# A change to a kernel

A Trainium2 kernel in raw Bass. Each change is traced through the code before it is run; then its result is given, and at the end why.

## The inputs

From the reference program:

~~~python
kernel_name = 'mk_recurrent_d2_jaxref_r8_8e7c6c'
~~~

The reference program's inputs, by name, type and shape:

~~~text
L0_attn_x: float32 [1, 2048, 128]
L0_attn_Wq: float32 [128, 128]
L0_attn_bq: float32 [128]
L0_attn_Wk: float32 [128, 128]
L0_attn_bk: float32 [128]
L0_attn_Wv: float32 [128, 128]
L0_attn_bv: float32 [128]
L0_ffn_Wqkv: float32 [384, 128]
L0_ffn_bqkv: float32 [384]
L0_ffn_Wo: float32 [128, 128]
L0_ffn_bo: float32 [128]
L0_ffn_g1: float32 [128]
L0_ffn_be1: float32 [128]
L0_ffn_g2: float32 [128]
L0_ffn_be2: float32 [128]
L0_ffn_Wg: float32 [8, 128]
L0_ffn_W1: float32 [8, 128, 512]
L0_ffn_b1: float32 [8, 512]
L0_ffn_W2: float32 [8, 512, 128]
L0_ffn_b2: float32 [8, 128]
L1_attn_W_qkv: float32 [128, 384]
L1_attn_W_out: float32 [128, 128]
L1_ffn_g1: float32 [128]
L1_ffn_g2: float32 [128]
L1_ffn_Wq: float32 [128, 128]
L1_ffn_Wkc: float32 [32, 128]
L1_ffn_Wvc: float32 [32, 128]
L1_ffn_Wo: float32 [128, 128]
L1_ffn_Wr: float32 [8, 128]
L1_ffn_expert_bias: float32 [8]
L1_ffn_sW1: float32 [128, 128]
L1_ffn_sW2: float32 [128, 128]
L1_ffn_sW3: float32 [128, 128]
L1_ffn_eW1: float32 [8, 128, 128]
L1_ffn_eW2: float32 [8, 128, 128]
L1_ffn_eW3: float32 [8, 128, 128]
~~~

## The kernel

This version passes the check below. Parts that the changes do not touch are left out, as marked.

~~~python
import math
from contextlib import ExitStack
import concourse.bass as bass
from concourse import mybir
P = 128
T = 2048
NT = T // P
D = 128
F32 = mybir.dt.float32
F32R = mybir.dt.float32r
BF16 = mybir.dt.bfloat16
I32 = mybir.dt.int32
# ... lines 13 to 22 left out
NEG = -1.0e30
CS = 64
NC = T // CS
H1 = 16
# ... lines 27 to 33 stand in the diff
HM = 4
DM = D // HM
SCM = float(DM) ** -0.5
R_ROWS = 3 * DM
# ... lines 38 to 73 left out
EARLY = 9
TG = 4
NG = NT // TG
# ... lines 77 to 81 left out
    def take(self, *shape):
        words = 1
        for d in shape:
            words *= d
        assert self.at + words <= self.size, (self.at, words, self.size)
        a = self.tensor[:, self.at:self.at + words]
        self.at += words
        names = "abcd"[:len(shape)]
        if len(shape) == 1:
            return a
        return a.rearrange(f"p ({' '.join(names)}) -> p {' '.join(names)}", **dict(zip(names, shape)))
class Link:
    def __init__(self, engine, sem):
        self.engine, self.sem, self.n = engine, sem, 0
    def mark(self, ins):
        self.n += 1
        ins.then_inc(self.sem, 1)
# ... lines 99 to 125 left out
def cuts(sizes):
    at, found = 0, []
    for n in sizes:
        found.append((at, at + n))
        at += n
    return found
def bass_recurrent_two_layers(nc, A, out):
    with ExitStack() as ctx:
        def sb(name, shape, dt=F32):
            return ctx.enter_context(nc.sbuf_tensor(name, shape, dt))
        def sem(name):
            return ctx.enter_context(nc.semaphore(name))
        ps = ctx.enter_context(nc.psum_tensor("ps", [P, 8, 512], F32))
        slots_in = nc.dram_tensor("slots_in", [WINDOWS * P, D], F32, kind="Internal").ap()
        slots_out = nc.dram_tensor("slots_out", [WINDOWS * P, D], F32, kind="Internal").ap()
        chunk_sums = nc.dram_tensor("chunk_sums", [NC, 2 * D], F32, kind="Internal").ap()
        region = Region(sb("region", [P, REGION]), REGION)
# ... lines 143 to 150 left out
        s0 = sb("s0", [P, NT, D])
# ... lines 152 to 159 left out
        b2_row = region.take(E0, D)
        ident = sb("ident", [P, P])
        ones = sb("ones", [P, P])
        before = sb("before", [P, P])
# ... lines 164 to 170 stand in the diff
        pair_ones = sb("pair_ones", [P, VZ])
        stats = sb("stats", [P, NT, 6])
        mv = sb("mv", [P, NT, 2])
        vare = sb("vare", [P, NT])
# ... lines 175 to 186 left out
        base = sb("base", [P, E0])
# ... lines 188 to 220 left out
        each_group = [slice(TG * g, TG * (g + 1)) for g in range(NG)]
        region.reset()
        sm = region.take(2, H1, CS)
        p1T = region.take(H1 // 2, P)
        q1T = region.take(T)
# ... lines 226 to 232 stand in the diff
        mx1 = region.take(2, H1)
        rden = region.take(2 * P)
        kraw = region.take(512)
        region.reset(16384)
        qkv = region.take(NT, D + 2 * DM)
# ... lines 238 to 248 left out
        rsm = region.take(HM)
        region.reset(6144)
        pm = region.take(HELD, 2 * HM * P)
        qmr = sb("qmr", [P, 4, HM * P], F32R)
# ... lines 253 to 258 stand in the diff
        lg1 = region.take(NT, E1)
        rw = region.take(NT, E1)
        mrow = region.take(NT)
# ... lines 262 to 276 left out
        halves = [slice(NT - TG, NT - TG // 2), slice(NT - TG // 2, NT)]
# ... lines 278 to 280 left out
        s_x = [sem(f"s_x{g}") for g in range(NG)]
# ... lines 282 to 295 left out
        o_done = sem("o_done"); og_ready = sem("og_ready"); og_stored = sem("og_stored")
        gathered = [sem(f"gathered{g}") for g in range(NG)]
        s_out = sem("s_out"); fin_ready = sem("fin_ready")
# ... lines 299 to 306 stand in the diff
        s1_filled = sem("s1_filled"); s1_ready = sem("s1_ready"); omT_filled = sem("omT_filled"); omT_ready = sem("omT_ready")
        mo_filled = sem("mo_filled"); x2_ready = sem("x2_ready"); nxT_filled = sem("nxT_filled"); nxT_ready = sem("nxT_ready")
        lg_filled = sem("lg_filled"); lg_ready = sem("lg_ready"); rpow_ready = sem("rpow_ready"); euler_ready = sem("euler_ready")
# ... lines 310 to 319 left out
        def window_experts(engine, i):
            _, e = nc.values_load_multi_w_load_instructions(
# ... lines 322 to 325 left out
        scores_of = lambda i: ps[:, 4 + (2 * (i % 2) if i < small else 0):8, :].rearrange("p b c -> p (b c)")[:, 0:(i + 1) * P]
# ... lines 327 to 331 left out
        def bank(n):
            return ps[:, n, :]
        small = NT // 2
        early_order = [("mha", g) for g in range(NG)]
# ... lines 336 to 338 left out
        early_order += [("v", 0), ("v", 1), ("v", 2), ("router", 0), ("norm", 3), ("ranks", 0), ("v", 3), ("scores", 0), ("scores", 1)]
        for i in range(EARLY):
            if i + 2 < EARLY:
                early_order.append(("scores", i + 2))
            early_order.append(("values", i))
            if i == 0:
                early_order.append(("slots", 0))
            if i == 2:
                early_order.append(("windows", 0))
        after = {EARLY + 1: [("added", 0), ("added", 1)],
# ... lines 349 to 355 stand in the diff
            late_order.append(("values", i))
            if i == EARLY + 4:
                late_order += [("gate", 0), ("gated", 0)]
            if i + 2 < NT:
                late_order.append(("scores", i + 2))
            late_order += after.get(i, [])
        attention_fill = {stage: NG + n for n, stage in enumerate(
            b for b in early_order + late_order if b[0] in ("values", "mha", "turn_y", "ranks"))}
        D_FILLS = dict(zip(
            ("xnT", "attention"),
            (a for a, _ in cuts([4, len(attention_fill)]))))
        A_FILLS = dict(zip(("proj", "turn"), (a for a, _ in cuts([16, sum(i // 4 + 1 for i in range(NT))]))))
        beside = {0: [("turn1", 1)], 1: [("k1", 1), ("q1", 1), ("expand", 1), ("gated", 3)],
                  2: [("v1", 1), ("turn1", 2)],
                  3: [("turn1", 3), ("qkv", 0), ("qkv", 1)], 4: [("k1", 2), ("q1", 2), ("expand", 2), ("split", 0), ("xsum", 0)],
                  5: [("qkv", 2), ("qkv", 3)], 6: [("v1", 2), ("kaT", 0), ("split", 1)], 7: [("qkv", 4), ("qkv", 5)],
                  8: [("k1", 3), ("q1", 3), ("expand", 3), ("cum", 0), ("split", 2)],
                  9: [("kaT", 1), ("qkv", 6), ("product", 0), ("product", 1)],
                  10: [("v1", 3), ("qkv", 7)],                  11: [("kaT", 2), ("cross", 0), ("product", 2), ("split", 3), ("query_tile", 0), ("query_tile", 1)],
                  12: [("cross", 1), ("query", 0), ("product", 3), ("weighted", 0)],
                  13: [("kaT", 3), ("cross", 2), ("weighted", 1), ("added1", 0)],
                  14: [("cross", 3), ("query", 1), ("weighted", 2), ("added1", 1)], 15: [("weighted", 3), ("added1", 2)]}
        chunk_order = []
# ... lines 379 to 404 stand in the diff
        drains = dict(turn1=1, k1=1, q1=1, v1=2, qkv=1, kaT=1, cum=1, cross=1, query=1)
        fills = [("turn1", 0), ("q1", 0), ("v1", 0)] + [b for b in chunk_order if b[0] in drains]
        fill_of = {b: n for n, b in enumerate(fills)}
        drained_before, drained_by = {}, {}
        for n, b in enumerate(fills):
            drained_before[b] = drained_by[fills[n - 1]] if n else 0
# ... lines 411 to 417 stand in the diff
        def _(sp):
            for g, r in enumerate(each_group):
                sp.dma_start(x[:, r, :], A["x"].rearrange("(t p) d -> p t d", p=P)[:, r, :]).then_inc(s_x[g], 16)
# ... lines 421 to 425 left out
            sp.dma_start(slots_in.rearrange("(w p) d -> p w d", p=P),
                         zeros[:, :].unsqueeze(1).broadcast_to([P, WINDOWS, D])).then_inc(s_zeroed, 16)
# ... lines 428 to 459 left out
        def _(pool):
# ... lines 461 to 467 left out
            link.mark(pool.affine_select(out=ident[:, :], in_=ident[:, :], compare_op=ALU.not_equal, fill=1.0,
                                         base=0, pattern=[[-1, P]], channel_multiplier=1))
            link.mark(pool.affine_select(out=before[:, :], in_=before[:, :], compare_op=ALU.is_gt, fill=0.0,
                                         base=0, pattern=[[1, P]], channel_multiplier=-1))
            link.mark(pool.affine_select(out=causal[:, :], in_=causal[:, :], compare_op=ALU.is_ge, fill=NEG,
                                         base=0, pattern=[[-1, P]], channel_multiplier=1))
# ... lines 474 to 476 left out
            link.mark(pool.iota(wstart[:, :, :], pattern=[[P, WINDOWS], [0, E0]], base=0, channel_multiplier=0,
# ... lines 478 to 480 left out
            def inverse_deviation(n, g, eps):
# ... lines 482 to 486 left out
                else:
                    link(pool.tensor_tensor(rstd[:, r], vare[:, r], mhalf[:, r], ALU.pow))
                    link(pool.tensor_tensor(shift[:, r], mv[:, r, 0], rstd[:, r], ALU.mult))
                    pool.tensor_scalar(shift[:, r], shift[:, r], -1.0, None, ALU.mult).then_inc(rstd_ready[n], 1)
            def inverse_root(n, g, eps):
                r = each_group[g]
                pool.wait_ge(var_ready[n], TG * (g + 1))
                link(pool.tensor_tensor(msq[:, r], mv[:, r, 0], mv[:, r, 0], ALU.mult))
# ... lines 495 to 497 left out
            for g in range(NG):
                inverse_deviation(0, g, 1e-5)
            pool.wait_ge(s_w0, 48)
            pool.tensor_scalar(bq_col[:, :], cols0[:, 2:3], float(D) ** -0.5, None, ALU.mult).then_inc(bq_ready, 1)
# ... lines 502 to 511 left out
            for g in range(1, NG):
                inverse_deviation(1, g, 1e-5)
            pool.wait_ge(slot_ready, 1)
            pool.wait_ge(y_ready, NT)
            pool.wait_ge(s_zeroed, 16)
            for t in range(NT):
                pool.indirect_dma_start(out=slots_in[:, :], out_offset=bass.IndirectOffsetOnAxis(ap=slot[:, t:t + 1], axis=0),
# ... lines 519 to 525 stand in the diff
                link.mark(pool.memset(pair_ones[CS * h:CS * (h + 1), h * D1:(h + 1) * D1], 1.0))
                link.mark(pool.memset(pair_ones[CS * h:CS * (h + 1), 4 * D1 + h * D1:4 * D1 + (h + 1) * D1], 1.0))
            link.wait()
            link.mark(pool.tensor_copy(ident_b[:, :], ident[:, :]))
            blocks = head_blocks[:, :].rearrange("p (h d) -> p h d", d=D1)
            link(pool.affine_select(out=blocks, in_=blocks, compare_op=ALU.is_ge, fill=0.0,
                                    base=0, pattern=[[-D1, H1], [0, D1]], channel_multiplier=1))
            link(pool.affine_select(out=blocks, in_=blocks, compare_op=ALU.is_ge, fill=0.0,
                                    base=D1 - 1, pattern=[[D1, H1], [0, D1]], channel_multiplier=-1))
            for c in range(2):
# ... lines 536 to 547 stand in the diff
            pool.wait_ge(og_stored, 16 * GROUPS)
            def gather(g):
                for t in range(TG * g, TG * (g + 1)):
                    pool.indirect_dma_start(out=moe[:, t, :], out_offset=None, in_=slots_out[:, :],
                                            in_offset=bass.IndirectOffsetOnAxis(ap=slot[:, t:t + 1], axis=0)).then_inc(gathered[g], 16)
            for g in range(NG):
                gather(g)
            pool.wait_ge(s_w1, 80)
            pool.tensor_scalar(wmq, wmq, rg1_col, None, ALU.mult).then_inc(wmq_ready, 1)
            pool.memset(vz[:, :, :, :], 0.0).then_inc(zeros_ready, 1)
            for g in range(NG):
                inverse_deviation(2, g, 1e-5)
            def rows_weighted(g):
                r = each_group[g]
                pool.wait_ge(z_ready, g + 1)
                pool.wait_ge(d_drained, attention_fill["values", TG * g + TG - 1] + 1)
                pool.tensor_tensor(s0[:, r, :], s0[:, r, :], moe[:, r, :], ALU.mult).then_inc(zs_ready, 1)
            def normalised(g):
                pool.wait_ge(rstd_ready[3], g + 1)
                for t in range(TG * g, TG * (g + 1)):
                    pool.tensor_scalar(xn[:, t, :], x[:, t, :], rstd[:, t:t + 1], shift[:, t:t + 1], ALU.mult, ALU.add).then_inc(xn0_ready, 1)
# ... lines 569 to 571 left out
            normalised(0)
            rows_weighted(2)
            inverse_deviation(3, 1, 1e-5)
            inverse_deviation(3, 2, 1e-5)
# ... lines 576 to 586 stand in the diff
                kv = qkv[:, r, D:D + DM]
                pool.wait_ge(high_ready, g + 1)
                pool.tensor_copy(ka[:, r, 2 * DM:3 * DM], ka[:, r, 0:DM]).then_inc(ka_ready, 1)
                pool.tensor_tensor(ka[:, r, DM:2 * DM].bitcast(F32R), kv, ka[:, r, 0:DM], ALU.subtract).then_inc(ka_ready, 1)
            def cross_product(g):
                pool.wait_ge(f_drained, max(drained_by["cum", 0], drained_by["q1", g]))
                if g >= 2:
                    pool.wait_ge(f_filled, fill_of["cross", g - 2] + 1)
                pool.tensor_tensor(qk[:, g % 2, :].rearrange("p (c s) -> p c s", s=CS),
                                   q1T[:, tokens(g)].rearrange("p (c s) -> p c s", s=CS),
                                   cums[:, 0, GC * g:GC * (g + 1)].unsqueeze(2).broadcast_to([P, GC, CS]), ALU.mult).then_inc(qk_ready, 1)
# ... lines 598 to 604 left out
            def cross_weighted(g):
                pool.wait_ge(f_drained, drained_by["cross", g])
                c_ = crossT[:, tokens(g)].rearrange("p (c s) -> p c s", s=CS)
                v_ = cums[:, 1, GC * g:GC * (g + 1)].unsqueeze(2).broadcast_to([P, GC, CS])
                pool.tensor_tensor(c_, c_, v_, ALU.mult).then_inc(cv_ready, 1)
                pool.wait_ge(cv_ready, 2 * g + 1)
                pool.tensor_tensor(c_, c_, v_, ALU.add).then_inc(cv_ready, 1)
            def second_roots(groups):
                r = slice(TG * groups[0], TG * (groups[-1] + 1))
                pool.wait_ge(rstd_ready[3], groups[-1] + 1)
                link(pool.tensor_tensor(msq[:, r], mv[:, r, 1], rstd[:, r], ALU.mult))
                link(pool.tensor_tensor(msq[:, r], msq[:, r], rstd[:, r], ALU.mult))
                link(pool.tensor_scalar(msq[:, r], msq[:, r], 1e-6, None, ALU.add))
                pool.tensor_tensor(rstdq[:, r], msq[:, r], mhalf[:, r], ALU.pow).then_inc(rstdq_ready, 1)
            def rows_normalised(g):
# ... lines 620 to 622 left out
                pool.wait_ge(x1_ready, NG)
                link(pool.memset(ka[:, :, R_ROWS:M_ROWS], 1.0))
            second_roots((0, 1, 2))
            steps = dict(gated=rows_normalised, expand=expand_keys, split=split_keys, product=cross_product, weighted=cross_weighted, added1=cross_added)
            for stage, i in chunk_order:
# ... lines 628 to 652 left out
            def shared_divided(i):
                pool.wait_ge(om_read, OSTEPS * i + 2)
                dst = at(om, i).rearrange("p (h d) -> p h d", h=HM)
                pool.tensor_tensor(dst, ol[:, :, :], rsm[:, :].unsqueeze(2).broadcast_to([P, HM, DM]), ALU.mult).then_inc(om_ready, 1)
# ... lines 657 to 691 left out
            def finish(n, some):
                pool.wait_ge(g1_ready, n + 1)
                pool.tensor_tensor(y[:, some, :], y[:, some, :], s0[:, some, :], ALU.mult).then_inc(prod_ready, 1)
# ... lines 695 to 702 left out
        def _(dve):
# ... lines 704 to 742 left out
            def router(_):
                dve.wait_ge(logits_filled, NG)
# ... lines 745 to 750 left out
                dve.tensor_tensor(onehot[:, :, :].rearrange("p e t -> p t e"), down_e[:, :, :],
                                  best[:, :].unsqueeze(2).broadcast_to([P, NT, E0]), ALU.is_equal).then_inc(onehot_ready, 1)
# ... lines 753 to 777 left out
            def row_max(i):
# ... lines 779 to 791 left out
            def attention_out(i):
# ... lines 793 to 798 left out
                dve.scalar_tensor_tensor(out=s0[:, i, :], in0=bank(k % 2)[:, 0:D], scalar=rinv[:, i:i + 1], in1=bv_row,
                                         op0=ALU.mult, op1=ALU.add).then_inc(d_drained, 1)
            def turned_y(g):
                k = attention_fill["turn_y", g]
                dve.wait_ge(d_filled, k + 1)
                dve.tensor_scalar(yT[:, 512 * g:512 * (g + 1)], bank(k % 2), cols0[:, 3:4], cols0[:, 4:5], ALU.mult, ALU.add).then_inc(d_drained, 1)
            steps = dict(scores=row_max, values=attention_out, mha=residual, norm=norm, turn_y=turned_y, router=router, ranks=places, slots=slots, windows=windows)
# ... lines 806 to 815 left out
            def mix(i, first=False, more=True):
# ... lines 817 to 823 left out
                if more:
# ... lines 825 to 835 left out
            mix(GROUPS - 1, more=False)
            def experts_added(g):
# ... lines 838 to 841 left out
            def gate_inputs(g):
                r = each_group[g]
                dve.wait_ge(zn_ready, TG * (g + 1))
                link(dve.tensor_tensor(moe[:, r, :], moe[:, r, :], rows(g2_row, TG), ALU.mult))
                dve.tensor_tensor(moe[:, r, :], moe[:, r, :], rows(be2_row, TG), ALU.add).then_inc(z_ready, 1)
            def gated(g):
# ... lines 848 to 850 left out
                link(dve.scalar_tensor_tensor(out=moe[:, r, :], in0=gt[:, r, :], scalar=1.0, in1=s0[:, r, :],
                                              op0=ALU.add, op1=ALU.mult))
                dve.scalar_tensor_tensor(out=x[:, r, :], in0=moe[:, r, :], scalar=0.5, in1=x[:, r, :],
                                         op0=ALU.mult, op1=ALU.add).then_inc(x1_ready, 1)
                dve.wait_ge(x1_ready, g + 1)
                variances(3, g, x)
            def drain1(stage, g, dst, src):
                dve.wait_ge(f_filled, fill_of[stage, g] + 1)
# ... lines 859 to 864 stand in the diff
                if g >= 2:
                    dve.wait_ge(pv_done, TG * (g - 1))
                else:
# ... lines 868 to 874 stand in the diff
            def high_keys(g):
                r = each_group[g]
                dve.wait_ge(f_drained, drained_by["qkv", 2 * g + 1])
                dve.tensor_copy(ka[:, r, 0:DM].bitcast(F32R), qkv[:, r, D:D + DM]).then_inc(high_ready, 1)
            def keys_turned(g):
                drain1("kaT", g, kr[0:M_ROWS, tokens(g)], bank(1)[0:M_ROWS, :]).then_inc(f_drained, 1)
            def chunk_sums(_):
                dve.wait_ge(f_drained, drained_by["turn1", 3])
                link(dve.tensor_reduce(xsum[:, :], xnT[:, :].rearrange("p (c s) -> p c s", s=CS), AX.X, ALU.add))
                link(dve.tensor_scalar(xsum[:, :], xsum[:, :], 1.0 / CS, None, ALU.mult))
                link(dve.tensor_tensor_scan(xcum[:, :], ones[:, 0:NC], xsum[:, :], 0.0, ALU.mult, ALU.add))
                dve.tensor_tensor(xcum[:, :], xcum[:, :], xsum[:, :], ALU.subtract).then_inc(xsum_ready, 1)
            def cumulated(_):
                dve.wait_ge(f_filled, fill_of["cum", 0] + 1)
                link.mark(dve.tensor_copy(cums[:, 0, :], bank(1)[:, 0:NC]))
                link(dve.tensor_scalar(cums[:, 1, :], bank(1)[:, NC:2 * NC], 0.25, None, ALU.mult))
                dve.sem_inc(f_drained, 1)
            def scores_of1(i):
                b = 4 + 2 * (i % 2)
                return ps[:, b:b + 2, :].rearrange("p b (h s) -> p (b h) s", s=CS)
            def chunk_max(i):
                dve.wait_ge(s_done, i + 1)
                dve.tensor_reduce(mx1[:, i % 2, :], scores_of1(i), AX.X, ALU.max).then_inc(mx1_ready, 1)
            def chunk_difference(i):
                dve.wait_ge(mx1_ready, i + 1)
                if i >= 2:
                    dve.wait_ge(p_turned, i - 1)
                dve.tensor_tensor(sm[:, i % 2, :, :], scores_of1(i), mx1[:, i % 2, :].unsqueeze(2).broadcast_to([P, H1, CS]),
                                  ALU.subtract).then_inc(s_read, 1)
            def chunk_out(i):
# ... lines 905 to 910 left out
                dve.tensor_tensor(o1T[:, (i - 1) * P:(i + 1) * P], parts[:, 0, :], rden[:, :], ALU.mult).then_inc(n_ready, 1)
# ... lines 912 to 936 left out
            def shared_divided(i):
                dve.wait_ge(om_read, OSTEPS * i + 2)
                dst = at(om, i).rearrange("p (h d) -> p h d", h=HM)
                dve.tensor_tensor(dst, ol[:, :, :], rsm[:, :].unsqueeze(2).broadcast_to([P, HM, DM]), ALU.mult).then_inc(om_ready, 1)
# ... lines 941 to 945 left out
            steps = dict(gated=gated, turn1=turned1, q1=queries1, v1=values1, split=high_keys, kaT=keys_turned, xsum=chunk_sums, cum=cumulated,
                         chunk_max=chunk_max, chunk_difference=chunk_difference, chunk_out=chunk_out,
# ... lines 948 to 967 left out
            def logits1(g):
                dve.wait_ge(lg_filled, g + 1)
                dve.tensor_tensor(lg1[:, each_group[g], :], bank(7)[:, 0:TG * E1].rearrange("p (t e) -> p t e", t=TG),
                                  eb_row[:, :].unsqueeze(1).broadcast_to([P, TG, E1]), ALU.add).then_inc(lg_ready, 1)
# ... lines 972 to 1040 left out
            def expert_rows(j, e):
# ... lines 1042 to 1046 left out
                dve.tensor_tensor(h1T[:, n_ % 2, :], sg[:, n_ % 2, :], bank(2 * (n_ % 2) + 1), ALU.mult).then_inc(h1T_ready, 1)
            def add_expert(j, e):
# ... lines 1049 to 1051 left out
                for t in range(q_):
# ... lines 1053 to 1056 left out
                    dve.scalar_tensor_tensor(out=a_, in0=bank(4 + n_ % 2)[:, t * P:(t + 1) * P], scalar=c_, in1=a_,
                                             op0=ALU.mult, op1=ALU.add).then_inc(e_read, 1)
# ... lines 1059 to 1119 left out
        def _(act):
            act.preload_act_table(ACT.Exp)
            def projected(n, g):
# ... lines 1123 to 1125 left out
                if n == 2:
                    act.wait_ge(bq_ready, 1)
                    act.activation(dst[n][:, 512 * g:512 * (g + 1)], bank(2 + k % 2), ACT.Identity,
                                   bias=bq_col[:, :], scale=float(D) ** -0.5).then_inc(a_drained, 1)
                elif n < 2:
                    act.activation(dst[n][:, 512 * g:512 * (g + 1)], bank(2 + k % 2), ACT.Identity,
                                   bias=cols0[:, n:n + 1], scale=1.0).then_inc(a_drained, 1)
                else:
                    act.activation(v[:, 4 * g:4 * g + 4, :].rearrange("p t d -> p (t d)"), bank(2 + k % 2),
                                   ACT.Copy).then_inc(a_drained, 1)
            def rows_turned(g):
                k = D_FILLS["xnT"] + g
                act.wait_ge(d_filled, k + 1)
                act.activation(xnT[:, 512 * g:512 * (g + 1)], bank(k % 2), ACT.Copy).then_inc(d_drained, 1)
            def normalise(n, g, src, dst, ready):
                act.wait_ge(rstd_ready[n], g + 1)
                for t in range(TG * g, TG * (g + 1)):
                    act.activation(dst[:, t, :], src[:, t, :], ACT.Identity, bias=shift[:, t:t + 1],
                                   scale=rstd[:, t:t + 1]).then_inc(ready, 1)
# ... lines 1145 to 1163 left out
            def turned(i, blocks):
                for b in blocks:
# ... lines 1166 to 1168 left out
                    act.activation(probT[:, k % 2, 0:n], bank(2 + k % 2)[:, 0:n], ACT.Copy).then_inc(a_drained, 1)
                    turn[0] += 1
            waiting = []
            def score(i):
                waiting.extend(pieces_of(i))
                if i < 2 or i == EARLY:
# ... lines 1175 to 1185 left out
            steps = dict(scores=score, values=value, yn=lambda g: normalise(1, g, y, y, yn_ready), k=lambda g: projected(1, g),
                         q=lambda g: projected(2, g), v=lambda g: projected(3, g))
            for stage, i in early_order:
                if stage in steps:
                    steps[stage](i)
# ... lines 1191 to 1200 left out
            def weights_copied(i):
                e = window_experts(mybir.EngineType.Activation, i)
                for b in range(GROUP):
                    act.activation(w1s[:, b, :], w1[:, e[b], :], ACT.Copy).then_inc(w1s_ready, 1)
# ... lines 1205 to 1210 left out
                odd_windows(i)
            act.wait_ge(o_done, GROUPS * 2)
            def first_keys(heads):
                act.wait_ge(mask_ready, 1)
# ... lines 1215 to 1224 stand in the diff
                    act.wait_ge(k4_ready, g)
                act.activation(kraw[:, :], bank(1), ACT.Copy).then_inc(f_drained, 1)
            def values1(g):
                act.wait_ge(f_filled, fill_of["v1", g] + 1)
# ... lines 1229 to 1232 left out
                act.activation(vz[0:CS, g % 2, :, :].rearrange("p n (x h d) -> p n x h d", x=3, h=2)[:, :, 0:3:2, 0, :],
                               bank(fill_bank("v1", g))[0:CS, :].rearrange("p (n e d) -> p n e d", e=2, d=D1), ACT.Copy).then_inc(f_drained, 1)
            def gate(g):
                r = each_group[g]
                act.wait_ge(z_ready, g + 1)
                act.activation(gt[:, r, :], moe[:, r, :], ACT.Tanh, scale=0.5).then_inc(g_ready, 1)
            def late_value(i):
                if i < NT - 1:
                    value(i)
                    return
# ... lines 1243 to 1249 stand in the diff
            for stage, i in late_order:
                if stage in steps:
                    steps[stage](i)
            def projected1(u):
                W3 = D + 2 * DM
                act.wait_ge(rstdq_ready, 1 if 2 * u + 1 < TG * (NG - 1) else 2)
                act.wait_ge(f_filled, fill_of["qkv", u] + 1)
                for n in range(2):
                    ins = act.activation(qkv[:, 2 * u + n, :], bank(1)[:, W3 * n:W3 * (n + 1)], ACT.Copy,
                                         scale=rstdq[:, 2 * u + n:2 * u + n + 1])
                ins.then_inc(f_drained, 1)
            def expert_halves(e):
                act.activation(eh[e], e13[:, e, :], ACT.Copy).then_inc(eh_ready, 1)
            def cross(g):
                act.wait_ge(f_filled, fill_of["cross", g] + 1)
                act.activation(crossT[:, tokens(g)], bank(1), ACT.Tanh, scale=0.5 * SC1).then_inc(f_drained, 1)
            def chunk_exponents(i):
                act.wait_ge(s_read, i + 1)
                act.activation(sm[:, i % 2, :, :], sm[:, i % 2, :, :], ACT.Exp, scale=SC1).then_inc(p_ready, 1)
            def chunk_turned(i):
# ... lines 1270 to 1272 left out
                act.activation(p1T[:, :, :], ps[:, 2:4, :].rearrange("p b (n c) -> p (b n) c", c=P), ACT.Copy).then_inc(pT_ready, 1)
                if i + 1 < NT:
                    chunk_exponents(i + 1)
            def queries(i, parity, first=False):
                act.wait_ge(q_turned, i - 1)
                act.activation(rows_of(i)[0:R_ROWS, :], bank(7)[0:R_ROWS, :], ACT.Copy).then_inc(qm_ready, 1)
            def maxima(i, parity):
                act.wait_ge(m_turned, i + 1)
                act.activation(rows_of(i)[R_ROWS:M_ROWS, :], bank(7)[0:M_ROWS - R_ROWS, :], ACT.Copy).then_inc(mr_ready, 1)
            def probabilities(i, t, first):
# ... lines 1283 to 1291 left out
                act.activation(pm[:, t // 2, t % 2 * HM * P:(t % 2 + 1) * HM * P], bank(SCORE_BANKS[n % 3]), ACT.Exp,
                               scale=SCM).then_inc(p_whole, 1)
            def sums(i):
# ... lines 1295 to 1297 left out
                act.activation(oT[:, :], bank(6), ACT.Copy).then_inc(oT_ready, 1)
            def query_tile(i, parity, first=False):
                if not first:
                    act.wait_ge(m_turned, i - 1)
                q = at(qkv, i)[:, 0:D].rearrange("p (h d) -> p h d", h=HM)
                act.activation(qtile2[:, parity, :, 0:DM].bitcast(F32R), q, ACT.Copy).then_inc(q_high_ready, 1)
                act.activation(qtile2[:, parity, :, DM:2 * DM].bitcast(F32R), q, ACT.Copy).then_inc(tile_ready, 1)
            def first_queries(i):
# ... lines 1306 to 1312 stand in the diff
            for stage, i in chunk_order:
                if stage in steps:
                    steps[stage](i)
            act.wait_ge(f_drained, drained_by["query", 1])
            act.sem_inc(qm_ready, 2)
            maxima(0, 0)
            def rows1_projected(g):
                act.wait_ge(s1_filled, g + 1)
                act.activation(s0[:, each_group[g], :].rearrange("p t d -> p (t d)"), bank(7), ACT.Copy).then_inc(s1_ready, 1)
            def outputs_turned(g):
                act.wait_ge(omT_filled, g + 1)
                act.activation(xnT[:, tokens(g)], bank(7), ACT.Copy).then_inc(omT_ready, 1)
            def scaled_rows(g, some):
                act.wait_ge(rstd_ready[4], g + 1)
                act.wait_ge(omT_ready, g + 1)
                for t in some:
                    act.activation(om[:, TG * g + t, :], xn[:, TG * g + t, :], ACT.Copy,
                                   scale=rstd[:, TG * g + t:TG * g + t + 1]).then_inc(nx_ready, 1)
            def rows_turned1(g):
                act.wait_ge(nxT_filled, g + 1)
                act.activation(xnT[:, tokens(g)], bank(7), ACT.Copy, scale=rg2_col).then_inc(nxT_ready, 1)
            def high_rows(g):
                act.wait_ge(nxT_ready, g + 1)
                act.activation(xh[g], xnT[:, tokens(g)], ACT.Copy).then_inc(xh_ready, 1)
            drained = dict(s1=rows1_projected, omT=outputs_turned, nxT=rows_turned1)
            def shared_tile(i, parity, first=False, more=True):
                if still(i, 2):
                    query_tile(i + 2, parity)
                for k in range(PAIRS):
# ... lines 1342 to 1347 left out
                    if k == TURN_SLOT // 2 and more:
# ... lines 1349 to 1394 left out
        def _(pe):
# ... lines 1396 to 1453 left out
            def scores(i):
# ... lines 1455 to 1484 left out
            def values(i):
# ... lines 1486 to 1498 left out
            def fill(stage, g):
                pe.wait_ge(f_drained, drained_before[stage, g])
                return bank(fill_bank(stage, g))
            def turn_next(g):
# ... lines 1503 to 1514 left out
                ins.then_inc(f_filled, 1)
            def keys1(g):
                if g == 0:
                    pe.wait_ge(s_w1, 80)
                    pe.wait_ge(f_drained, drained_by["turn1", 0])
                    pe.matmul(bank(fill_bank("k1", 0)), wk1, xnT[:, tokens(0)], start=True, stop=True).then_inc(k0_filled, 1)
                    return
                pe.matmul(fill("k1", g), wk1, xnT[:, tokens(g)], start=True, stop=True).then_inc(f_filled, 1)
            def queries1(g):
                pe.matmul(fill("q1", g), wq1, xnT[:, tokens(g)], start=True, stop=True).then_inc(f_filled, 1)
            def values1(g):
# ... lines 1526 to 1531 left out
                ins.then_inc(f_filled, 1)
            steps = dict(scores=lambda i: scores(i) if i < 2 else None, values=values, mha=mha, turn_y=turn_y, logits=logits, ranks=ranks, v=project_values,
# ... lines 1534 to 1539 left out
            pe.wait_ge(d_drained, attention_fill["values", EARLY - 1] + 1)
            pe.wait_ge(prob_ready, probs_before(EARLY))
# ... lines 1542 to 1581 left out
            mix(GROUPS - 1, more=False)
            pe.wait_ge(og_ready, GROUPS * GROUP)
            last_tile = {4: turn_next, 8: keys1, 12: queries1}
            steps = dict(scores=scores, values=values, v1=values1)
            for stage, i in late_order:
                if stage in steps:
                    steps[stage](i)
# ... lines 1589 to 1591 left out
            pe.wait_ge(mask_ready, 1)
            def project1(u):
                W3 = D + 2 * DM
                o = fill("qkv", u)
# ... lines 1596 to 1598 left out
                ins.then_inc(f_filled, 1)
            def turn_keys(g):
# ... lines 1601 to 1604 left out
                ins.then_inc(f_filled, 1)
            def cumulate(_):
# ... lines 1607 to 1609 left out
                pe.matmul(o[:, NC:2 * NC], wv1, xcum[:, :], start=True, stop=True).then_inc(f_filled, 1)
            def cross(g):
                o = fill("cross", g)
                pe.wait_ge(qk_ready, g + 1)
                pe.matmul(o, head_blocks[:, :], qk[:, g % 2, :], start=True, stop=True).then_inc(f_filled, 1)
            def chunk_scores(i):
# ... lines 1616 to 1646 stand in the diff
                    pe.wait_ge(pT_ready, i)
                flat = sm[:, i % 2, :, :].rearrange("p h s -> p (h s)")
                for n in range(H1 // 2):
                    ins = pe.transpose(ps[:, 2 + n // 4, P * (n % 4):P * (n % 4 + 1)], flat[:, P * n:P * (n + 1)], ident[:, :])
                ins.then_inc(p_turned, 1)
            def chunk_weigh(i):
# ... lines 1653 to 1656 left out
                pe.wait_ge(f_drained, drained_by["v1", g])
                if i >= 2:
                    pe.wait_ge(n_ready, i // 2)
                for c in range(2):
                    for e in range(2):
                        for j in range(4):
# ... lines 1663 to 1675 stand in the diff
                    o = d_fill(k0 + g)
                    for t in range(4 * g, 4 * g + 4):
                        if ready is not None:
                            pe.wait_ge(ready, first + t + 1)
# ... lines 1680 to 1682 left out
            def seven(drained, count):
                while last_use:
                    pe.wait_ge(*last_use.pop())
                last_use.append((drained, count))
# ... lines 1687 to 1720 left out
            def weigh(i, r, first):
                if r == 0 and not first:
                    pe.wait_ge(oT_ready, i)
                for t in ROUNDS[r]:
                    g = t % PARTS
                    pe.wait_ge(p_whole, i * NT + t + 1)
                    pe.matmul(bank(6)[DM * g:DM * (g + 1), :], qkv[:, t, D + DM:D + 2 * DM],
                              pm[:, t // 2 % HELD, t % 2 * HM * P:(t % 2 + 1) * HM * P],
                              start=(t < PARTS), stop=(t + PARTS >= NT), skip_group_check=True)
# ... lines 1730 to 1733 left out
                pe.matmul(bank(6)[DM * PARTS:P, :], ones[:, 0:DM], sp[:, r % SUM_RING, :], start=(r == 0), stop=(r == NR - 1),
                          skip_group_check=True).then_inc(round_done, 1)
# ... lines 1736 to 1741 left out
            def first_queries(i):
                o = fill("query", i)
# ... lines 1744 to 1747 left out
                ins.then_inc(f_filled, 1)
            def first_maximum(u):
                if u == 0:
                    pe.wait_ge(f_drained, drained_by[fills[-1]])
                elif u == 1:
                    pe.wait_ge(s_read, NT - 1)
                elif u == 3:
                    pe.wait_ge(s_read, NT)
# ... lines 1756 to 1762 stand in the diff
            turn_maxima(0, 0)
            pe.wait_ge(pT_ready, NT)
            pe.wait_ge(mx_read, MU)
            def project_rows(g):
# ... lines 1767 to 1795 left out
            prepared = dict(s1=project_rows, omT=turn_outputs, mo=project_outputs, nxT=turn_rows1, lg=logits1)
            def shared_tile(i, parity, first=False, more=True):
# ... lines 1798 to 1889 left out
~~~

## The check

Each version is built for the chip and then run in the instruction-level simulator with its race detector on. The run must end, and the outputs must be finite and agree with the reference within bounds. A version can fail by a data race, a semaphore race, a deadlock, NaN or inf, wrong values, a read of memory that it has not written, or a refusal by the build. The simulator fills memory that was never written with NaN and refuses most reads of bytes that still belong to an earlier tile.

## Change 1, to the kernel above

~~~diff
--- before.py
+++ after.py
@@ -27,7 +27,9 @@
 D1 = D // H1
 VZ = 6 * D1
 GC = NC // 4
-HG = 4
+HB = H1 // 2
+FIRST_ACT = 5
+KEYS_POOL = (0, 3, 5, 5)
 SC1 = float(D1) ** -0.5
 MASKED = -65000.0
 REGION = 23872
@@ -164,7 +166,7 @@
         causal = sb("causal", [P, P])
         zeros = sb("zeros", [P, D])
         amask = sb("amask", [P, CS])
-        mask4 = sb("mask4", [P, HG])
+        mask8 = sb("mask8", [P, HB])
         ident_b = sb("ident_b", [P, P], BF16)
         amask_b = sb("amask_b", [P, CS], BF16)
         head_blocks = sb("head_blocks", [P, D])
@@ -226,7 +228,7 @@
         qk = region.take(2, 512)
         region.reset(8192)
         vz = region.take(2, 4 * GC, VZ)
-        k4 = region.take(2, GC, HG, CS)
+        k8_even = region.take(GC, HB, CS)
         xsum = region.take(NC)
         xcum = region.take(NC)
         cums = region.take(2, NC)
@@ -253,6 +255,10 @@
         rows_of = lambda i: qmr[:, i % 4, :]
         kr = sb("kr", [P, T], F32R)
         ehl = sb("ehl", [P, 2 * ES, 2 * D], F32R)
+        k8_first = region.tensor[:, 6144:8192].rearrange("p (c h s) -> p c h s", c=GC // 2, h=HB)
+        k8_last = s0[:, :, :].rearrange("p t d -> p (t d)").rearrange("p (c h s) -> p c h s", c=GC // 2, h=HB)
+        k8_parts = [[k8_even], [k8_first, k8_last]]
+        k8_of = lambda g, c: k8_even[:, c] if g % 2 == 0 else (k8_first if c < GC // 2 else k8_last)[:, c % (GC // 2)]
         eh = [ehl[:, e, :] for e in range(ES)]
         el = [ehl[:, ES + e, :] for e in range(ES)]
         region.reset(4352)
@@ -299,8 +305,8 @@
         s_w1 = sem("s_w1")
         zn_ready = sem("zn_ready"); z_ready = sem("z_ready"); zs_ready = sem("zs_ready"); xn0_ready = sem("xn0_ready"); g_ready = sem("g_ready"); x1_ready = sem("x1_ready")
         xsum_ready = sem("xsum_ready"); mask_ready = sem("mask_ready"); zeros_ready = sem("zeros_ready")
-        k0_filled = sem("k0_filled"); k4_ready = sem("k4_ready"); f_filled = sem("f_filled"); f_drained = sem("f_drained")
-        s_done = sem("s_done"); half_done = sem("half_done"); s_read = sem("s_read"); mx1_ready = sem("mx1_ready")
+        k0_filled = sem("k0_filled"); k4_ready = sem("k4_ready"); k4_rest = sem("k4_rest"); f_filled = sem("f_filled"); f_drained = sem("f_drained")
+        s_done = sem("s_done"); s_read = sem("s_read"); mx1_ready = sem("mx1_ready")
         p_ready = sem("p_ready"); p_turned = sem("p_turned"); pT_ready = sem("pT_ready"); pv_done = sem("pv_done")
         rden_ready = sem("rden_ready"); n_ready = sem("n_ready"); high_ready = sem("high_ready"); ka_ready = sem("ka_ready")
         qk_ready = sem("qk_ready"); cv_ready = sem("cv_ready"); o1_ready = sem("o1_ready")
@@ -349,7 +355,7 @@
                  EARLY + 2: [("added", 2), ("added", 3)],
                  EARLY + 3: [("scaled", 0), ("scaled", 1), ("inputs", 0), ("inputs", 1)],
                  EARLY + 4: [("gate", 1), ("scaled", 2), ("scaled", 3), ("inputs", 2), ("gated", 1)],
-                 EARLY + 5: [("gate", 2), ("turn1", 0), ("inputs", 3), ("q1", 0), ("gated", 2)],
+                 EARLY + 5: [("gate", 2), ("turn1", 0), ("inputs", 3), ("first_keys", 0), ("q1", 0), ("gated", 2)],
                  EARLY + 6: [("v1", 0), ("gate", 3), ("xn1", 1), ("xn1", 2)]}
         late_order = [("scores", EARLY), ("scores", EARLY + 1)]
         for i in range(EARLY, NT):
@@ -379,26 +385,19 @@
         for i in range(NT + 2):
             more = beside.get(i, [])
             if i < NT:
-                chunk_order.append(("chunk_scores", i))
-            chunk_order += more[0:1] if i else []
-            if i < NT:
-                chunk_order.append(("chunk_rest", i))
-            if i < NT:
-                chunk_order.append(("chunk_max", i))
+                chunk_order += [("chunk_scores", i), ("chunk_max", i)]
             if i >= 2:
                 chunk_order.append(("chunk_weigh", i - 2))
-            chunk_order += more[1:2]
+            if i < NT:
+                chunk_order.append(("chunk_difference", i))
             if i == 1:
                 chunk_order.append(("exponents", 0))
-            if i < NT:
-                chunk_order.append(("chunk_difference", i))
-            if i == 0:
-                chunk_order += more
+            chunk_order += more[0:1]
             if 2 <= i <= NT:
                 chunk_order.append(("chunk_out", i - 2))
             if 1 <= i <= NT:
                 chunk_order.append(("chunk_turn", i - 1))
-            chunk_order += more[2:]
+            chunk_order += more[1:]
             if i >= NT - 1:
                 chunk_order += [("max0", u) for u in FIRST_MAXIMA[i - NT + 1]]
         chunk_order.append(("chunk_out", NT - 1))
@@ -411,7 +410,9 @@
             drained_by[b] = drained_before[b] + drains[b[0]]
         tokens = lambda g: slice(512 * g, 512 * (g + 1))
         fill_bank = lambda stage, g: {"turn1": 4, "k1": 5, "q1": 6, "v1": 7}[stage] if g == 0 and stage in ("turn1", "k1", "q1", "v1") else 1
-        slot_of = lambda m: 4 * (m // 2 % 2) + 2 * (m // 4) + m % 2
+        def halves_of(g):
+            keys = kraw[:, :].rearrange("p (c s) -> p c s", s=CS)
+            return [keys] if g % 2 == 0 else [keys[:, 0:GC // 2, :], keys[:, GC // 2:GC, :]]
         rows = lambda r, n: r.unsqueeze(1).broadcast_to([P, n, D])
         block = ctx.enter_context(nc.Block())
         @block.sync
@@ -519,7 +520,7 @@
                                         in_=y[:, t, :], in_offset=None).then_inc(scattered, 16)
             pool.wait_ge(scattered, 16 * NT)
             link.mark(pool.memset(amask[:, :], 0.0))
-            link.mark(pool.memset(mask4[:, :], 1.0))
+            link.mark(pool.memset(mask8[:, :], 1.0))
             link.mark(pool.memset(head_blocks[:, :], 1.0))
             link(pool.memset(pair_ones[:, :], 0.0))
             for h in range(2):
@@ -536,12 +537,12 @@
                 v_ = amask[CS * c:CS * (c + 1), :]
                 link(pool.affine_select(out=v_, in_=v_, compare_op=ALU.is_ge, fill=MASKED / SC1,
                                              base=0, pattern=[[-1, CS]], channel_multiplier=1))
-            for g in range(D // 32):
-                m_ = mask4[32 * g:32 * (g + 1), :]
+            for g in range(2):
+                m_ = mask8[CS * g:CS * (g + 1), :]
                 link(pool.affine_select(out=m_, in_=m_, compare_op=ALU.is_ge, fill=0.0,
-                                        base=0, pattern=[[-D1, HG]], channel_multiplier=1))
+                                        base=0, pattern=[[-D1, HB]], channel_multiplier=1))
                 link(pool.affine_select(out=m_, in_=m_, compare_op=ALU.is_ge, fill=0.0,
-                                             base=D1 - 1, pattern=[[D1, HG]], channel_multiplier=-1))
+                                             base=D1 - 1, pattern=[[D1, HB]], channel_multiplier=-1))
             link.mark(pool.tensor_copy(amask_b[:, :], amask[:, :]))
             link.wait()
             pool.sem_inc(mask_ready, 1)
@@ -576,11 +577,13 @@
             rows_weighted(3)
             def expand_keys(g):
                 pool.wait_ge(f_drained, drained_by["k1", g])
-                if g >= 2:
+                if g == 1:
+                    pool.wait_ge(x1_ready, NG)
+                else:
                     pool.wait_ge(s_done, TG * (g - 1))
-                for h in range(HG):
-                    ins = pool.tensor_scalar(k4[:, g % 2, :, h, :], kraw[:, :].rearrange("p (c s) -> p c s", s=CS), mask4[:, h:h + 1],
-                                             None, ALU.mult)
+                for h in range(KEYS_POOL[g]):
+                    for part, keys in zip(k8_parts[g % 2], halves_of(g)):
+                        ins = pool.tensor_scalar(part[:, :, h, :], keys, mask8[:, h:h + 1], None, ALU.mult)
                 ins.then_inc(k4_ready, 1)
             def split_keys(g):
                 r = each_group[g]
@@ -859,6 +862,13 @@
                 return dve.tensor_copy(dst, src)
             def turned1(g):
                 drain1("turn1", g, xnT[:, tokens(g)], bank(fill_bank("turn1", g))).then_inc(f_drained, 1)
+            def first_keys(_):
+                dve.wait_ge(mask_ready, 1)
+                dve.wait_ge(k0_filled, 1)
+                for h in range(FIRST_ACT, HB):
+                    ins = dve.tensor_scalar(k8_even[:, :, h, :], bank(fill_bank("k1", 0)).rearrange("p (c s) -> p c s", s=CS),
+                                            mask8[:, h:h + 1], None, ALU.mult)
+                ins.then_inc(k4_rest, 1)
             def queries1(g):
                 drain1("q1", g, q1T[:, tokens(g)], bank(fill_bank("q1", g))).then_inc(f_drained, 1)
             def values1(g):
@@ -868,7 +878,8 @@
                     dve.wait_ge(zeros_ready, 1)
                 drain1("v1", g, vz[CS:P, g % 2, :, :].rearrange("p n (x h d) -> p n x h d", x=3, h=2)[:, :, 0:3:2, 1, :],
                        bank(fill_bank("v1", g))[CS:P, :].rearrange("p (n e d) -> p n e d", e=2, d=D1)).then_inc(f_drained, 1)
-            steps = dict(scores=row_max, values=attention_out, added=experts_added, inputs=gate_inputs, gated=gated, turn1=turned1, q1=queries1, v1=values1)
+            steps = dict(scores=row_max, values=attention_out, added=experts_added, inputs=gate_inputs, gated=gated, turn1=turned1, q1=queries1, v1=values1,
+                         first_keys=first_keys)
             for stage, i in late_order:
                 if stage in steps:
                     steps[stage](i)
@@ -1215,10 +1226,20 @@
                 act.wait_ge(k0_filled, 1)
                 act.wait_ge(x1_ready, 2)
                 for h in heads:
-                    ins = act.activation(k4[:, 0, :, h, :], bank(fill_bank("k1", 0)).rearrange("p (c s) -> p c s", s=CS), ACT.Copy,
-                                         scale=mask4[:, h:h + 1])
-                if h == HG - 1:
+                    ins = act.activation(k8_even[:, :, h, :], bank(fill_bank("k1", 0)).rearrange("p (c s) -> p c s", s=CS), ACT.Copy,
+                                         scale=mask8[:, h:h + 1])
+                if h == FIRST_ACT - 1:
                     ins.then_inc(k4_ready, 1)
+            def expand_keys(g):
+                act.wait_ge(f_drained, drained_by["k1", g])
+                if g == 1:
+                    act.wait_ge(x1_ready, NG)
+                else:
+                    act.wait_ge(s_done, TG * (g - 1))
+                for h in range(KEYS_POOL[g], HB):
+                    for part, keys in zip(k8_parts[g % 2], halves_of(g)):
+                        ins = act.activation(part[:, :, h, :], keys, ACT.Copy, scale=mask8[:, h:h + 1])
+                ins.then_inc(k4_rest, 1)
             def keys1(g):
                 act.wait_ge(f_filled, fill_of["k1", g] + 1)
                 if g >= 2:
@@ -1243,7 +1264,7 @@
                 turned(i, (0, 4, 8))
                 first_keys((0, 1))
                 turned(i, (12,))
-                first_keys((2, 3))
+                first_keys(range(2, FIRST_ACT))
             steps = dict(scores=score, values=late_value, gate=gate, v1=values1,
                          scaled=lambda g: normalise(2, g, moe, moe, zn_ready),
                          xn1=lambda g: normalise(3, g, x, xn, xn_ready))
@@ -1306,7 +1327,7 @@
                 act.wait_ge(f_filled, fill_of["query", i] + 1)
                 act.activation(rows_of(i)[0:R_ROWS, :], bank(1)[0:R_ROWS, :], ACT.Copy).then_inc(f_drained, 1)
             act.wait_ge(s_w1, 80)
-            steps = dict(k1=keys1, v1=values1, qkv=projected1, cross=cross, query=first_queries,
+            steps = dict(k1=keys1, v1=values1, expand=expand_keys, qkv=projected1, cross=cross, query=first_queries,
                          xn1=lambda g: normalise(3, g, x, xn, xn_ready),
                          query_tile=lambda i: query_tile(i, i, first=True),
                          exponents=chunk_exponents, chunk_turn=chunk_turned)
@@ -1616,31 +1637,24 @@
                 g, p = i // TG, i % 2
                 pe.wait_ge(f_drained, drained_by["q1", g])
                 pe.wait_ge(k4_ready, g + 1)
+                pe.wait_ge(k4_rest, g + 1)
                 if i == 1:
                     pe.wait_ge(f_drained, drained_by["v1", 0])
                 if i >= 2:
                     pe.wait_ge(s_read, i - 1)
-                for c in range(2):
-                    for b in range(2):
-                        k = CS * ((c + b) % 2)
+                for b in range(2):
+                    r = slice(CS * b, CS * (b + 1))
+                    for c in range(2):
                         o = ps[CS * c:CS * (c + 1), 4 + 2 * p + b, :].rearrange("p (h s) -> p h s", s=CS)
-                        pe.matmul(o, ident_b[k:k + CS, k:k + CS], amask_b[k:k + CS, :].unsqueeze(1).broadcast_to([CS, H1 // 2, CS]),
+                        pe.matmul(o, ident_b[r, r], amask_b[r, :].unsqueeze(1).broadcast_to([CS, HB, CS]),
                                   start=True, stop=False, skip_group_check=True)
-                head_products(i, 0).then_inc(half_done, 1)
-            def head_products(i, wave):
-                g, p, n = i // TG, i % 2, HG * CS
                 for b in range(2):
+                    r = slice(CS * b, CS * (b + 1))
                     for c in range(2):
-                        k = (b + c + wave) % 2
-                        r = slice(32 * (2 * k + b), 32 * (2 * k + b + 1))
-                        ins = pe.matmul(ps[CS * c:CS * (c + 1), 4 + 2 * p + b, n * k:n * (k + 1)],
-                                        q1T[r, P * i + CS * c:P * i + CS * (c + 1)],
-                                        k4[r, g % 2, 2 * (i % TG) + c, :, :].rearrange("p h s -> p (h s)"),
+                        ins = pe.matmul(ps[CS * c:CS * (c + 1), 4 + 2 * p + b, :], q1T[r, P * i + CS * c:P * i + CS * (c + 1)],
+                                        k8_of(g, 2 * (i % TG) + c)[r, :, :].rearrange("p h s -> p (h s)"),
                                         start=False, stop=True, skip_group_check=True)
-                return ins
-            def chunk_rest(i):
-                pe.wait_ge(half_done, i + 1)
-                head_products(i, 1).then_inc(s_done, 1)
+                ins.then_inc(s_done, 1)
             def chunk_turn(i):
                 pe.wait_ge(p_ready, i + 1)
                 if i >= 1:
@@ -1663,13 +1677,13 @@
                             at_ = P * (i % 2) + CS * c
                             pe.matmul(o[32 * j:32 * (j + 1), at_:at_ + CS],
                                       vz[:, g % 2, 4 * (2 * (i % TG) + c) + j, 2 * D1 * e:2 * D1 * (e + 2)],
-                                      p1T[:, slot_of(2 * j + e), CS * c:CS * (c + 1)], start=(e == 0), stop=(e == 1),
+                                      p1T[:, 2 * j + e, CS * c:CS * (c + 1)], start=(e == 0), stop=(e == 1),
                                       skip_group_check=True)
                 for e in range(2):
                     for j in range(4):
                         at_ = P * (2 + i % 2)
                         ins = pe.matmul(o[32 * j:32 * (j + 1), at_:at_ + P], pair_ones[:, 2 * D1 * e:2 * D1 * (e + 2)],
-                                        p1T[:, slot_of(2 * j + e), :], start=(e == 0), stop=(e == 1), skip_group_check=True)
+                                        p1T[:, 2 * j + e, :], start=(e == 0), stop=(e == 1), skip_group_check=True)
                 ins.then_inc(pv_done, 1)
             def turn1(k0, src, ready, first):
                 for g in range(4):
@@ -1756,7 +1770,7 @@
                 maximum(0, u, 0, first=True)
             steps = dict(turn1=turn_next, k1=keys1, q1=queries1, v1=values1, qkv=project1, kaT=turn_keys, cum=cumulate, cross=cross,
                          query=first_queries, max0=first_maximum,
-                         chunk_scores=chunk_scores, chunk_rest=chunk_rest, chunk_turn=chunk_turn, chunk_weigh=chunk_weigh)
+                         chunk_scores=chunk_scores, chunk_turn=chunk_turn, chunk_weigh=chunk_weigh)
             for stage, i in chunk_order:
                 if stage in steps:
                     steps[stage](i)
~~~

### Trace

1. Hunks in order.
- Constants: `HG = 4` becomes `HB = 8`, `FIRST_ACT = 5`, `KEYS_POOL = (0, 3, 5, 5)`.
- `mask4` [P,4] becomes `mask8` [P,8].
- `k4` (2,8,4,64) becomes `k8_even` (8,8,64), 4096 words both.
- New views: `k8_first` on region words 6144:8192, `k8_last` on all of `s0`; `k8_parts`, `k8_of`.
- Semaphore `k4_rest` added, `half_done` removed.
- `late_order` gains ("first_keys", 0) after "values" 14.
- `chunk_order` rearranged, "chunk_rest" removed.
- `slot_of` removed, `halves_of` added.
- Pool: mask over 64 partitions; `expand_keys` writes heads below `KEYS_POOL[g]`, new waits.
- DVE: new `first_keys`, reads bank 5, writes heads 5..7.
- ACT: `first_keys` heads 0..4 from bank 5; new `expand_keys` reading `kraw`.
- PE: `chunk_scores` waits on `k4_rest`, K=64 matmuls into banks 4+2p+b; `p1T` indexed directly.

2. Shapes. T=2048, CS=64: NC=32, GC=8, D1=8, HB=8. `k8_even` is 8·8·64 = 4096 words, as `k4` was 2·8·4·64 = 4096, so `xsum` onward stay put. `k8_first` is 4·8·64 = 2048 words, which fits 6144:8192. `s0` is NT·D = 2048 words, which fits `k8_last`. No space grows beyond 16 bytes of mask.

3. Mask. For `mask8[64g:64g+64]` the first select keeps p − 8h ≥ 0, the second 7 − p + 8h ≥ 0, so head h keeps local rows 8h..8h+7. Global head 8b+h sits on rows 64b+8h.., matching `r = slice(CS*b, CS*(b+1))`. `scores_of1` views "(b h) s", so the head index is 8b+h in natural order, and `p1T[:, 2*j+e]` needs no permutation. `amask[r]` holds the same 64×64 causal block for either half. The arithmetic agrees.

4. Who touches bank 5 for group 0? `fill_bank("k1", 0)` is 5. PE writes it once: `pe.matmul(bank(fill_bank("k1", 0)), wk1, ...).then_inc(k0_filled, 1)`. Before the change only ACT read it, in its `first_keys`. Now there are two readers.
- ACT: waits `mask_ready` 1, `k0_filled` 1, `x1_ready` 2, then `act.activation(k8_even[:, :, h, :], bank(fill_bank("k1", 0))...)` for h = 0,1, then `turned(i, (12,))`, then h = 2,3,4. This runs in `late_value(15)`.
- DVE: waits `mask_ready` 1, `k0_filled` 1, then `dve.tensor_scalar(k8_even[:, :, h, :], bank(fill_bank("k1", 0))...)` for h = 5,6,7.
Both read all 128 partitions, all 512 columns of bank 5.

5. Position in the late order. With EARLY = 9, NT = 16: `after[14]` is gate 2, turn1 0, inputs 3, first_keys 0, q1 0, gated 2; then comes ("values", 15), then `after[15]`. DVE order: `attention_out(14)`, `turned1(0)`, `gate_inputs(3)`, `first_keys`, `queries1(0)`, `gated(2)`, `attention_out(15)`. ACT order: `value(14)`, `gate(2)`, then `late_value(15)`: `turned(15,(0,4,8))`, `first_keys((0,1))`, `turned(15,(12,))`, `first_keys(2..4)`.

6. Does anything order DVE's bank 5 reads before ACT's? ACT's printed waits: `k0_filled` comes from PE, `mask_ready` from Pool, and `x1_ready` ≥ 2 is raised by DVE `gated(1)` in `after[13]`, which precedes DVE's `first_keys`. `gate(2)` waits `z_ready` 3 from `gate_inputs(2)`, also earlier. `x1_ready` 3 from `gated(2)` would follow it, but ACT asks only for 2. `k4_rest` is waited on by PE `chunk_scores` only. `turned` waits on PE's transposes (lines 1166 to 1168 left out); PE's own path there, `last_tile = {4: turn_next, 8: keys1, 12: queries1}`, waits through `fill("q1", 0)` on `f_drained` = `drained_before["q1",0]` = 1, which is `turned1(0)`, again before DVE's `first_keys`. No printed wait puts DVE's reads before ACT's h = 0,1.

7. The reverse order? DVE's `first_keys` waits on nothing ACT raises after its bank 5 reads; `k4_ready` is waited on by PE and by `keys1`. Both readers are released by the same `k0_filled` increment. The Trainium skill, "PSUM — Partial Sum Buffer", states that a ScalarE read and a VectorE read on the same bank and quadrant at once raise `PSUM_COLLISION`, reads against reads included, and that engines must be kept apart per bank × quadrant. The passing `values1` pair splits its bank by partitions, `[0:CS]` on ACT and `[CS:P]` on DVE, which avoids this; the new pair does not split. This is an unordered same-bank access by two engines.

8. DVE's write to `k8_even`. ACT guards its write with `x1_ready` 2; DVE itself produced that count earlier. Whether the bytes at region 8192+`vz` were last read by another engine is decided in lines left out. Heads 5..7 and 0..4 are disjoint words.

9. A second question: `kraw` reuse. ACT `keys1(g)` writes `kraw` after `k4_ready` ≥ g for g ≥ 2. `k4_ready` counts: ACT group 0 gives 1, Pool g=1 gives 2, so Pool's read for g−1 is covered. ACT's own `expand_keys(g-1)` reads `kraw` on the same engine earlier; its last read raises `k4_rest`, which PE's `chunk_scores` waits for before the `k1` matmul whose `f_filled` `keys1(g)` waits for. `k4_rest` counts: DVE gives 1, ACT g=1..3 give 2..4; ACT's g=1 increment follows `k1` 1's drain, which follows PE `chunk_scores(0)` and its wait for `k4_rest` 1, so the increments are ordered.

10. `k8_even` at g = 2. `expand_keys(2)` waits `s_done` ≥ 4: scores 0..3 have read group 0's keys. It sits in `beside[4]`, after `chunk_scores(4)`. For g = 3 it waits `s_done` ≥ 8: scores 4..7 are done with the odd buffers. For g = 1, `x1_ready` ≥ 4 means `gated(3)` has read `s0`; "gated" 3 is in `beside[1]` on DVE and depends on `g_ready` from ACT `gate(3)` in the late order, so no cycle forms. The earlier owner of region 6144:8192 is in lines left out. `s0` is rewritten by `rows1_projected` only after the chunk loop.

11. PE matmuls. Banks 4+2p+b: row tile b writes bank b only, column tile c takes partitions 64c... Each bank is written from one row tile, so the removed `half_done` wait has no remaining job. `start=True` clears only the two quadrants of its c, and the following `start=False` adds onto set bits. Output is 512 fp32 columns, one bank. `chunk_scores(0)` overwrites bank 5 after both `k4_ready` 1 and `k4_rest` 1.

12. New order, i = 1: scores 1, max 1, difference 1, exponents 0, k1 1, turn 0, q1 1, expand 1, gated 3. `chunk_difference(2)` waits `p_turned` 1 from turn 0, issued at i = 1. `chunk_weigh(0)` at i = 2 follows turn 0. `chunk_out(0)` follows it. No wait points forward.

13. Weighing. The layouts, counts and order close. The one open fault is steps 4 to 7: DVE and ACT both read all of bank 5, released by the same `k0_filled`, with no printed semaphore between them. It lies in the late order, before the chunk loop, and the absence of ordering holds on every schedule. The forecast is a PSUM bank conflict reported as a data race; the remaining doubt is the unseen waits inside `turned`.

Verdict before the run: it fails with a data race (chance of passing: 17 in 100).

### Result

The version failed with a data race.

~~~text
PsumBankConflict: PSUM bank conflict (core 0): Activation READ(ps) and the earlier DVE READ(ps) both use PSUM bank 5, partitions 0-31, and nothing orders them: the earlier instruction is DVE instruction #368 and engine Activation is only synchronized with DVE instructions through #363.
Prior Instruction I-1978 : DVE TensorScalarPtr out=[dt.float32@region_set+11712:[[23872, 128], [512, 8], [1, 64]]] in=[dt.float32@ps_set+2560:[[4096, 128], [1, 512]], dt.float32@mask8_set+7:[[8, 128], [1, 1]]] op0=AluOpType.mult reverse0=False op1=AluOpType.bypass reverse1=False apply_transpose=False is_tensor_scalar_addr=False is_scalar_tensor_tensor=False is_tensor_tensor_scan=False negate_second_output=False  update:S[k4_rest]++1
Current Instruction I-4034 : ACT Activation wait:S[x1_ready]>=2 out=[dt.float32@region_set+11264:[[23872, 128], [512, 8], [1, 64]]] in=[dt.float32@ps_set+2560:[[4096, 128], [1, 512]], 0, dt.float32@mask8_set:[[8, 128], [1, 1]], 0] func=ActivationFunctionType.Copy 
~~~

## Trying a fix

Steps 4 to 7 found this fault: the message's Activation I-4034 and DVE #368 (I-1978) both read bank 5, and ACT knows DVE only through #363. `first_keys` on ACT must wait for DVE's existing `k4_rest` increment; the reverse wait would hold DVE behind tile 15's last turn.

~~~diff
--- before.py
+++ after.py
@@ -1226,4 +1226,5 @@
                 act.wait_ge(k0_filled, 1)
                 act.wait_ge(x1_ready, 2)
+                act.wait_ge(k4_rest, 1)
                 for h in heads:
                     ins = act.activation(k8_even[:, :, h, :], bank(fill_bank("k1", 0)).rearrange("p (c s) -> p c s", s=CS), ACT.Copy,
~~~

DVE raises `k4_rest` after head 7, so all its bank 5 reads finish before ACT's first. DVE needs only `mask_ready` and PE's `k0_filled`, reached after ACT has turned blocks 0, 4 and 8, so no cycle should form. ACT's later `k4_rest` increments follow this wait. The remaining risk is an earlier owner of `k8_even`, now written over 4096 words, or of words 6144 to 8192, in left-out lines. Chance of passing: 84 in 100.

The patched version passed the check.

The run confirms one wait: no conflict, race or deadlock remained (the patched version was not run on a chip). It cures the fault, giving up the overlap of ACT's and DVE's expansion of group 0. "DVE needs only `mask_ready` and PE's `k0_filled`" is false: `turned1(0)` and `gate_inputs(3)` stand earlier in its queue, with waits on `f_filled` and `zn_ready`. The place of `k0_filled` among the turned blocks rests on left-out lines.

## Why change 1 failed

The rule is that of step 7, from the Trainium skill's page "PSUM — Partial Sum Buffer": engines are kept apart per bank × quadrant, reads against reads included, and colliding readers mostly get wrong data. A chip would be harmed whenever the two streams overlap (not run). In the passing kernel ACT's `first_keys` had no DVE partner on that bank, so its waits on PE, Pool and `x1_ready` were enough.

The trace in hindsight. Steps 4 to 7 decided it. One sentence is false, in step 12: "No wait points forward." ACT's and Pool's `expand_keys(1)` wait for `x1_ready` ≥ `NG`, whose last count comes from ("gated", 3), and that stands after ("expand", 1) in `beside[1]`. The wait is on another engine's queue and closes no cycle, as step 10 says, so it has no part in this fault. Step 6 rested on the left-out waits of `turned`; the message settles that doubt. Steps 8 and 10 left the earlier users of `k8_even` and of region words 6144:8192 to unprinted lines. The patched version keeps the `x1_ready` ≥ `NG` wait of step 10 and the `keys1` wait of step 9 unchanged, and the check raised nothing there. The trace named no second fault.

To carry over. When the draining of one PSUM bank is split between ScalarE and VectorE and both read in the same 32-partition quadrant, check that all reads of one are ordered before the first read of the other, for example by a direct wait on an increment attached to its last read or by a chain of waits that leads back to one. A shared wait on the matmul's semaphore releases both readers together and orders neither against the other.
